# A change to a kernel

A Trainium2 kernel in Tile for eight cores. Each change is traced through the code before it is run; then its result is given, and at the end why.

## The inputs

From the reference program:

~~~python
kernel_name = 'mk_prb_d1_jaxref_r4_c28868'
~~~

The reference program's inputs, by name, type and shape, before any split over the cores:

~~~text
L0_attn_x: bfloat16 [4, 512, 512]
L0_attn_Wq: bfloat16 [512, 512]
L0_attn_bq: bfloat16 [512]
L0_attn_Wk: bfloat16 [512, 512]
L0_attn_bk: bfloat16 [512]
L0_attn_Wv: bfloat16 [512, 512]
L0_attn_bv: bfloat16 [512]
L0_attn_Wo: bfloat16 [512, 512]
L0_attn_bo: bfloat16 [512]
L0_ffn_gate_cp: bfloat16 [8134]
L0_ffn_up_cp: bfloat16 [8134]
L0_ffn_down_cp: bfloat16 [8134]
~~~

## The kernel

This version passes the check below.

~~~python
import numpy as np
import ml_dtypes
import concourse.bass as bass
from concourse import mybir
from concourse.libnrt import ArmIdentity, get_dma_mask_from_physical
BF = mybir.dt.bfloat16
F32 = mybir.dt.float32
I32 = mybir.dt.int32
AF = mybir.ActivationFunctionType
OP = mybir.AluOpType
ET = mybir.EngineType
AX = mybir.AxisListType
NCTRL = 8134
NB, BQ, NTAP = 52, 20, 6
KR = BQ * NTAP
XW = 1024
PADL = 16
SAFE = 60.0
QS = float(1.0 / np.sqrt(32.0))
GROUPS = [list(range(8))]
UNITS = {4: (0, 0, 4), 5: (0, 4, 8), 6: (1, 0, 4), 7: (1, 4, 6), 8: (1, 6, 8)}
NARM = 128
KOFF = [0, 512, 896, 1152]
def input_shard_spec():
    return {
        "L0_attn_x": (("core_b", "hbm"), None, None),
        "L0_attn_Wq": (None, "core_a"),
        "L0_attn_Wk": (None, "core_a"),
        "L0_attn_Wv": (None, "core_a"),
        "L0_attn_Wo": ("core_a", None),
        "L0_attn_bq": ("core_a",),
        "L0_attn_bk": ("core_a",),
        "L0_attn_bv": ("core_a",),
    }
def _xq(ql):
    return (ql // 140) * 139 + ql % 140
def _spline_tables():
    n = 2048 * 512
    t = np.linspace(0.0, NCTRL - 1.0, n, dtype=np.float64)
    i = np.clip(np.floor(t).astype(np.int64), 0, NCTRL - 2)
    f = (t - i).astype(np.float32).astype(np.float64)
    f2, f3 = f * f, f * f * f
    co = np.stack([0.5 * (-f + 2 * f2 - f3), 0.5 * (2 - 5 * f2 + 3 * f3),
                   0.5 * (f + 4 * f2 - 3 * f3), 0.5 * (-f2 + f3)])
    idx = np.stack([np.clip(i + k, 0, NCTRL - 1) for k in (-1, 0, 1, 2)])
    nt = np.zeros((8, BQ, NTAP, NB, 128), np.float64)
    base = []
    ql = np.arange(1024)
    x = _xq(ql)
    pp = np.arange(128)
    for c in range(8):
        s = (1024 * c + ql)[:, None] * 128 + pp[None, :]
        ix = idx[:, s] - x[None, :, None]
        lo = int(ix.min())
        assert ix.max() - lo < NTAP, (c, lo, ix.max())
        base.append(lo)
        for k in range(4):
            np.add.at(nt, (c, (ql % BQ)[:, None], ix[k] - lo, (ql // BQ)[:, None], pp[None, :]), co[k][s])
    assert min(base) + PADL >= 0
    assert max(base) + NTAP + XW <= NCTRL + PADL
    return nt.reshape(8, KR, NB * 128).astype(ml_dtypes.bfloat16), base
SLOPE = 2.0 ** (-0.5 * (np.arange(16) + 1))
def _attn_tables():
    out = np.zeros((8, 128, 40), np.float32)
    for c in range(8):
        half = c // 4
        for g in range(2):
            for qt in range(4):
                for h in range(4):
                    out[c, :, g * 16 + qt * 4 + h] = SLOPE[half * 8 + g * 4 + h] * (384 - 128 * qt)
        out[c, :, 32] = 1.0 / 16 if half else 1.0
        for h in range(4):
            out[c, 32 * h, 36 + h] = 1.0
    return out
def _bf(a):
    return np.asarray(a, np.float32).astype(ml_dtypes.bfloat16)
def _shift_tables():
    out = np.zeros((8, 128, 2, 512), ml_dtypes.bfloat16)
    q = np.arange(512)
    for c in range(8):
        for g in range(2):
            for h in range(4):
                sl = SLOPE[c // 4 * 8 + g * 4 + h]
                hi = _bf(sl)
                lo = _bf(sl - np.float32(hi))
                o = out[c, 32 * h:32 * h + 32, g]
                o[0] = _bf(-sl * (q - 511.0))
                for r in range(1, 16):
                    o[r] = _bf((q % 128) // 8 == r - 1)
                o[16] = o[18] = hi
                o[17] = o[19] = lo
    return out
def _aug_tables():
    out = np.zeros((32, 4, 2, 128), np.float32)
    k = np.arange(128)
    out[0] = 1.0
    for r in range(1, 16):
        out[r, :, 0, :] = np.where(k >= 8 * r, -30000.0, 0.0)
    for kt in range(4):
        out[16:18, kt] = 128.0 * kt - 512.0
        out[18:20, kt] = k + 1.0
    return np.tile(_bf(out), (4, 1, 1, 1))
def _const_tables():
    out = np.zeros((128, 128 + BQ * 2 + 128 + 32), np.float32)
    out[:, 0:128] = np.eye(128)
    for r in range(KR):
        out[r, 128 + r // NTAP] = 1.0
        out[r, 128 + BQ + r // NTAP] = 0.5
    out[:, 168:296] = 1.0
    a = np.arange(128)
    out[:, 296:328] = a[:, None] // 32 == np.arange(32)[None, :] % 4
    return _bf(out)
def kernel(tc, ins, outs):
    nc = tc.nc
    x_d = ins["L0_attn_x"]
    wq_d, wk_d, wv_d, wo_d = (ins["L0_attn_W" + s] for s in "qkvo")
    bq_d, bk_d, bv_d, bo_d = (ins["L0_attn_b" + s] for s in "qkvo")
    cps = [ins["L0_ffn_%s_cp" % s] for s in ("gate", "up", "down")]
    out_d = outs[0].rearrange("b s d -> (b s) d")
    nt_np, base = _spline_tables()
    NTD = nc.inline_tensor(nt_np, name="spline_nt")
    ATD = nc.inline_tensor(_attn_tables(), name="attn_tab")
    STD = nc.inline_tensor(_shift_tables(), name="shift_tab")
    GTD = nc.inline_tensor(_aug_tables(), name="aug_tab")
    CTD = nc.inline_tensor(_const_tables(), name="const_tab")
    for c in range(8):
        assert (c * 65066 + 883) // 64 == base[c] + PADL
    sb = tc.sbuf_pool(name="sb", bufs=1)
    psF = tc.psum_pool(name="psF", bufs=2)
    psC = tc.psum_pool(name="psC", bufs=2)
    dr = tc.tile_pool(name="dr", bufs=1, space=bass.MemoryType.DRAM)
    wk = tc.sbuf_pool(name="wkp", bufs=3)
    with sb as sb, psF as psF, psC as psC, dr as dr, wk as wkp, tc.manual_schedule():
        phase = {}
        def open_banks(bufs):
            if phase:
                phase["cm"].__exit__(None, None, None)
            phase["cm"] = tc.psum_pool(name="psA%d" % len(phase), bufs=bufs)
            phase["pool"] = phase["cm"].__enter__()
            phase[len(phase)] = None
        def bank1(name):
            return phase["pool"].tile([128, 512], F32, name=name, tag="A")
        def bank4(name):
            return phase["pool"].tile([128, 4, 512], F32, name=name, tag="A")
        def bankF(name):
            return psF.tile([128, 512], F32, name=name, tag="F")
        def bankC(name):
            return psC.tile([128, 512], F32, name=name, tag="C")
        cpad = dr.tile([2 * PADL + 3 * NCTRL], BF, name="cpad")
        def cpd(w):
            return dict(out=cpad[PADL + w * NCTRL:PADL + (w + 1) * NCTRL].rearrange("(a b) -> a b", a=14), in_=cps[w][:].rearrange("(a b) -> a b", a=14))
        warm = sb.tile([128, 512], BF, name="warm")
        nc.vector.memset(warm[:], 0.0)
        x_sb = sb.tile([128, 4, 512], BF, name="x_sb")
        xr = x_d[0].rearrange("(t p) f -> p t f", p=128)
        wsb = {}
        for nm_, d in (("q", wq_d), ("k", wk_d), ("v", wv_d)):
            wsb[nm_] = sb.tile([128, 4, 256], BF, name="w" + nm_)
        actw = sb.tile([128, 2], F32, name="actw")
        eps = sb.tile([128, 1], F32, name="eps")
        nc.vector.memset(eps[:], 1e-5)
        for t in range(4):
            (nc.scalar if t % 2 else nc.sync).dma_start(out=x_sb[:, t, :], in_=xr[:, t, :])
        nc.scalar.activation(actw[:, 0:1], warm[:, 0:1], AF.Sqrt)
        for w in range(3):
            nc.gpsimd.dma_start(**cpd(w))
        ends, pads = cpad[0:PADL], cps[0][0:PADL]
        nc.scalar.dma_start(out=bass.AP(tensor=ends.tensor, offset=ends.offset, ap=[[PADL + 3 * NCTRL, 2], [1, PADL]]),
                            in_=bass.AP(tensor=pads.tensor, offset=pads.offset, ap=[[0, 2], [1, PADL]]))
        ct = sb.tile([128, 328], BF, name="ct")
        nc.sync.dma_start(out=ct[:], in_=CTD[:])
        ident, rmask, rmaskh, ones = ct[:, 0:128], ct[0:KR, 128:148], ct[0:KR, 148:168], ct[:, 168:296]
        hsel = ct[:, 296:328]
        pid = nc.sync.partition_id()
        bqk = sb.tile([128, 4], BF, name="bqk")
        nc.gpsimd.dma_start(out=wsb["q"][:], in_=wq_d[:].rearrange("(c p) n -> p c n", p=128))
        cpx = sb.tile([KR, 3, XW], BF, name="cpx")
        off = nc.sync.snap((pid * 65066 + 883) // 64)
        nt = sb.tile([KR, NB, 128], BF, name="nt")
        def ntload(a, b):
            nc.sync.dma_start(out=nt[:, a:b, :].rearrange("p a b -> p (a b)"),
                              in_=NTD[bass.ds(pid, 1), :, a * 128:b * 128].rearrange("a p f -> (a p) f"))
        bvb = sb.tile([128, 256], BF, name="bvb")
        nc.sync.dma_start(out=wsb["k"][:], in_=wk_d[:].rearrange("(c p) n -> p c n", p=128))
        nc.sync.dma_start(out=bqk[:, 0:2], in_=bq_d[:].rearrange("(g p) -> p g", p=128))
        nc.sync.dma_start(out=bqk[:, 2:4], in_=bk_d[:].rearrange("(g p) -> p g", p=128))
        srcw = cpad[bass.ds(off, 2 * NCTRL + XW)]
        for w in range(3):
            nc.sync.dma_start(out=cpx[:, w, :], in_=bass.AP(tensor=srcw.tensor, offset=srcw.offset + w * NCTRL, ap=[[0, BQ], [1, NTAP], [1, XW]]))
        nc.sync.dma_start(out=wsb["v"][:], in_=wv_d[:].rearrange("(c p) n -> p c n", p=128))
        ntload(0, 24)
        nc.sync.dma_start(out=bvb[:], in_=bv_d[:].unsqueeze(0).to_broadcast([128, 256]))
        ntload(24, 40)
        ntload(40, 52)
        at = sb.tile([128, 40], F32, name="at")
        nc.sync.dma_start(out=at[:], in_=ATD[bass.ds(pid, 1), :, :].rearrange("a p f -> (a p) f"))
        nm = sb.tile([128, 2, 512], BF, name="nm")
        nc.sync.dma_start(out=nm[:], in_=STD[bass.ds(pid, 1), :, :, :].rearrange("a p g f -> (a p) g f"))
        aug = sb.tile([128, 4, 2, 128], BF, name="aug")
        nc.sync.dma_start(out=aug[:], in_=GTD[:])
        bob = sb.tile([128, 512], BF, name="bob")
        nc.sync.dma_start(out=bob[:], in_=bo_d[:].unsqueeze(0).to_broadcast([128, 512]))
        wo = sb.tile([128, 2, 512], BF, name="wo")
        nc.sync.dma_start(out=wo[:], in_=wo_d[:].rearrange("(g p) n -> p g n", p=128))
        pidv = nc.vector.partition_id()
        halfv = pidv // 4
        def warmup(n):
            wp = bankC("wp")
            for _ in range(n):
                nc.tensor.matmul(wp[:], lhsT=warm[:, 0:128], rhs=warm[:], start=True, stop=True)
        gu = [sb.tile([128, 2, 2, 4, 128], BF, name="gu%d" % i) for i in range(1, 4)]
        dw = sb.tile([128, 8, 512], BF, name="dw")
        rb = [sb.tile([128, 512], BF, name="rb%d" % i) for i in range(2)]
        ob = [[sb.tile([128, k, 256], BF, name="ob%d%d" % (i, k)) for k in (3, 4)] for i in range(4)]
        warmup(8)
        arms = {a.logical: a for a in (ArmIdentity(k, n=NARM) for k in range(NARM))}
        def mask(a, b):
            return get_dma_mask_from_physical(a.pa.phys, b.pa.phys)
        def bits(m):
            return bin(m).count("1")
        def send(arm, peer, dst, src, sem):
            cc.remote_dma(dst, src, remote_sem=sem, pid=peer.pa.pnc, routing_id=peer.pa.rid, dma_engine_mask=mask(arm, peer))
        bqf = sb.tile([128, 4], F32, name="bqf")
        st = sb.tile([128, 4, 6], F32, name="st")
        mv = sb.tile([128, 4, 2], F32, name="mv")
        ve = sb.tile([128, 4], F32, name="ve")
        rs = sb.tile([128, 4], F32, name="rs")
        xn = sb.tile([128, 4, 512], BF, name="xn")
        xnT = sb.tile([128, 4, 512], BF, name="xnT")
        def stats(t):
            nc.vector.bn_stats(st[:, t, :], x_sb[:, t, :])
        def aggr(t):
            nc.vector.bn_aggr(mv[:, t, :], st[:, t, :])
        def rstd(t):
            nc.scalar.activation(ve[:, t:t + 1], mv[:, t, 1:2], AF.Sqrt, bias=eps[:])
        def recs(t):
            nc.vector.reciprocal(rs[:, t:t + 1], ve[:, t:t + 1])
        def norm(t):
            nc.vector.tensor_scalar(xn[:, t, :], x_sb[:, t, :], mv[:, t, 0:1], rs[:, t:t + 1], op0=OP.subtract, op1=OP.mult)
        def xpose(t):
            tp = psF.tile([128, 4, 128], BF, name="tp", tag="F")
            for c in range(4):
                nc.tensor.transpose(tp[:, c, :], xn[:, t, c * 128:(c + 1) * 128], ident)
            nc.scalar.copy(xnT[:, :, t * 128:(t + 1) * 128], tp[:])
        cc_cm = tc.collective(replica_groups=GROUPS, shared_outs=[t[:] for t in gu + [dw] + rb] + [o[:] for p in ob for o in p], sems=14)
        cc = cc_cm.__enter__()
        wt = sb.tile([128, 512], F32, name="wt")
        nc.gpsimd.iota(wt[:], pattern=[[1, 512]], base=-511, channel_multiplier=0, allow_small_or_imprecise_dtypes=True)
        nc.gpsimd.affine_select(wt[:, 384:512], wt[:, 384:512], pattern=[[-1, 128]], compare_op=OP.is_ge, fill=-3e7, base=0, channel_multiplier=1)
        qT = sb.tile([128, 2, 512], BF, name="qT")
        kT = sb.tile([128, 2, 512], BF, name="kT")
        v = sb.tile([128, 4, 256], BF, name="v")
        R = sb.tile([KR, NB, 3, BQ], BF, name="R")
        wgu = sb.tile([128, 2, 2, 4, 128], BF, name="wgu")
        wd8 = sb.tile([128, 2, 4, 512], BF, name="wd8")
        M = sb.tile([128, 2, 4, 4], F32, name="M")
        Mt = sb.tile([128, 4, 4, 32], BF, name="Mt")
        P = [sb.tile([128, 4, 1280], BF, name="P%d" % g) for g in range(2)]
        ctx = sb.tile([128, 2, 2, 2, 128], BF, name="ctx")
        pq = []
        def qq(t):
            if t == 0:
                pq.extend(bankC("pq") for _ in range(2))
            for g in range(2):
                for c in range(4):
                    nc.tensor.matmul(pq[g][:, t * 128:(t + 1) * 128], lhsT=wsb["q"][:, c, g * 128:(g + 1) * 128], rhs=xnT[:, c, t * 128:(t + 1) * 128],
                                     start=c == 0, stop=c == 3)
            if t == 3:
                for g in range(2):
                    nc.scalar.activation(qT[:, g, :], pq[g][:], AF.Identity, bias=bqf[:, g:g + 1], scale=QS)
        pk = []
        def kk(t):
            if t == 0:
                pk.extend(bank1("pk") for _ in range(2))
            for g in range(2):
                for c in range(4):
                    nc.tensor.matmul(pk[g][:, t * 128:(t + 1) * 128], lhsT=wsb["k"][:, c, g * 128:(g + 1) * 128], rhs=xnT[:, c, t * 128:(t + 1) * 128],
                                     start=c == 0, stop=c == 3)
            if t == 3:
                nc.scalar.activation(kT[:, 0, :], pk[0][:], AF.Identity, bias=bqf[:, 2:3])
                nc.vector.tensor_scalar(kT[:, 1, :], pk[1][:], bqf[:, 3:4], None, op0=OP.add)
        pvs = {}
        def vv(t):
            t2, tt = t // 2, t % 2
            if tt == 0:
                pvs[t2] = bank1("pv")[:].rearrange("p (a b) -> p a b", a=2)
            for c in range(4):
                nc.tensor.matmul(pvs[t2][:, tt, :], lhsT=xnT[:, c, t * 128:(t + 1) * 128], rhs=wsb["v"][:, c, :], start=c == 0, stop=c == 3)
        def vev(t2):
            nc.vector.tensor_tensor(v[:, t2 * 2:t2 * 2 + 2, :], pvs[t2], bvb[:].unsqueeze(1).to_broadcast([128, 2, 256]), op=OP.add)
        def masks(w):
            m = rmaskh if w == 2 else rmask
            i0 = cpx[:, w, 0:973]
            i0 = bass.AP(tensor=i0.tensor, offset=i0.offset, ap=[list(i0.ap[0]), [139, 7], [20, 7], [1, 20]])
            nc.vector.tensor_tensor(R[:, 0:49, w, :].rearrange("p (g b) q -> p g b q", g=7), i0,
                                    m.unsqueeze(1).unsqueeze(1).to_broadcast([KR, 7, 7, BQ]), op=OP.mult)
            nc.vector.tensor_tensor(R[:, 49:51, w, :], cpx[:, w, 973:1013].rearrange("p (b q) -> p b q", b=2),
                                    m.unsqueeze(1).to_broadcast([KR, 2, BQ]), op=OP.mult)
            nc.vector.tensor_tensor(R[:, 51, w, 0:4], cpx[:, w, 1013:1017], m[:, 0:4], op=OP.mult)
        spl = {}
        def spline(bk):
            ps = spl[bk] = bank1("ps")[:, 0:480].rearrange("p (w q) -> p w q", w=3)
            nq = 160 if bk < 6 else 64
            for b8 in range(8):
                b = bk * 8 + b8
                if b >= NB:
                    break
                m = min(BQ, nq - b8 * BQ)
                nc.tensor.matmul(ps[:, :, b8 * BQ:b8 * BQ + m], lhsT=nt[:, b, :], rhs=R[:, b, :, 0:m], start=True, stop=True)
        def splineg(bk, act):
            nq = 160 if bk < 6 else 64
            o0, no = bk * 40, nq // 4
            lo = o0
            while lo < o0 + no:
                hi = min(o0 + no, (lo // 128 + 1) * 128)
                dst, src = wgu[:, lo // 128, :, :, lo % 128:lo % 128 + hi - lo], spl[bk][:, 0:2, (lo - o0) * 4:(hi - o0) * 4].rearrange("p w (o c) -> p w c o", c=4)
                (nc.scalar.copy if act else nc.vector.tensor_copy)(dst, src)
                lo = hi
        def splined(bk, act):
            nq = 160 if bk < 6 else 64
            dst = wd8[:, :, 0, :].rearrange("p h (i o) -> p h i o", i=8)[:, :, :, bk * 10:bk * 10 + nq // 16]
            src = spl[bk][:, 2, 0:nq].rearrange("p (o h i) -> p h i o", h=2, i=8)
            (nc.scalar.copy if act else nc.vector.tensor_copy)(dst, src)
        def smax(g, qt):
            kw = (qt + 1) * 128
            s2 = bank4("s2")
            for h in range(4):
                r = slice(32 * h, 32 * h + 32)
                nc.tensor.matmul(s2[:, h, 0:kw], lhsT=qT[r, g, qt * 128:qt * 128 + 128], rhs=kT[r, g, 0:kw], start=True, stop=True)
            for h in range(4):
                full = wkp.tile([128, 512], F32, name="full")
                nc.vector.scalar_tensor_tensor(full[:, 0:kw], wt[:, 512 - kw:512], float(SLOPE[g * 4 + h]), s2[:, h, 0:kw], op0=OP.mult, op1=OP.add)
                nc.vector.reduce_max(M[:, g, qt, h:h + 1], full[:, 0:kw], axis=AX.X)
        def nmx(g):
            nc.vector.memset(Mt[:], 0.0)
            nc.vector.tensor_tensor(Mt[:, :, :, 0], at[:, g * 16:g * 16 + 16].rearrange("p (a b) -> p a b", a=4), M[:, g], op=OP.subtract)
            tp = phase["pool"].tile([128, 4, 1024], BF, name="tpm", tag="A")[:, :, 0:128]
            for qt in range(4):
                nc.tensor.transpose(tp[:, qt, :], Mt[:, qt].rearrange("p a b -> p (a b)"), ident)
            for h in range(4):
                r = slice(32 * h, 32 * h + 1)
                nc.vector.tensor_copy(nm[r, g, :].rearrange("p (a b) -> p a b", a=4), tp[r])
        def sexp(g, kt):
            n = 512 - kt * 128
            s1 = bank4("s1")
            for h in range(4):
                r = slice(32 * h, 32 * h + 32)
                nc.tensor.matmul(s1[:, h, 0:n], lhsT=kT[r, g, kt * 128:kt * 128 + 128], rhs=qT[r, g, kt * 128:512], start=True, stop=False)
            for h in range(4):
                r = slice(32 * h, 32 * h + 32)
                nc.tensor.matmul(s1[:, h, 0:128], lhsT=aug[r, kt, 0, :], rhs=nm[r, g, kt * 128:kt * 128 + 128], start=False, stop=kt == 3)
            if kt < 3:
                for h in range(4):
                    r = slice(32 * h, 32 * h + 32)
                    nc.tensor.matmul(s1[:, h, 128:n], lhsT=aug[r, kt, 1, :], rhs=nm[r, g, kt * 128 + 128:512], start=False, stop=True)
            nc.scalar.activation(P[g][:, :, KOFF[kt]:KOFF[kt] + n], s1[:, :, 0:n], AF.Exp)
            dg = P[g][:, :, KOFF[kt]:KOFF[kt] + 128]
            nc.gpsimd.affine_select(dg, dg, pattern=[[0, 4], [1, 128]], compare_op=OP.is_ge, fill=0.0, base=0, channel_multiplier=-1)
        pcl = {}
        def av(g, kt):
            n = 512 - kt * 128
            if kt == 0:
                pcl[g] = (bankC("pc"), bankC("pl"))
            pc, pl = pcl[g]
            for h in range(4):
                r = slice(32 * h, 32 * h + 32)
                nc.tensor.matmul(pc[r, kt * 128:512], lhsT=v[:, kt, (g * 4 + h) * 32:(g * 4 + h) * 32 + 32], rhs=P[g][:, h, KOFF[kt]:KOFF[kt] + n],
                                 start=kt == 0, stop=kt == 3)
            for h in range(4):
                r = slice(32 * h, 32 * h + 32)
                nc.tensor.matmul(pl[r, kt * 128:512], lhsT=ones[:, 0:32], rhs=P[g][:, h, KOFF[kt]:KOFF[kt] + n], start=kt == 0, stop=kt == 3)
        rds = {}
        def recip(g):
            dt_ = sb.tile([128, 16, 32], F32, name="dt%d" % g)
            nc.vector.transpose(dt_[:].rearrange("p a b -> p (a b)"), pcl[g][1][:])
            rds[g] = dt_
        def recip2(g):
            dt_ = rds[g]
            rf = sb.tile([128, 16], F32, name="rf%d" % g)
            rds[g] = sb.tile([128, 512], F32, name="rd%d" % g)
            nc.vector.reciprocal(rf[:], dt_[:, :, 0])
            nc.vector.tensor_copy(dt_[:], rf[:].unsqueeze(2).to_broadcast([128, 16, 32]))
            nc.vector.transpose(rds[g][:], dt_[:].rearrange("p a b -> p (a b)"))
        def ctxo(g, half):
            po = halfv if half else 1 - halfv
            c = slice(half * 256, half * 256 + 256)
            nc.vector.tensor_tensor(ctx[:, g, :, bass.ds(po, 1), :].rearrange("p s a t -> p s (a t)"), pcl[g][0][:, c].rearrange("p (s t) -> p s t", s=2),
                                    rds[g][:, c].rearrange("p (s t) -> p s t", s=2), op=OP.mult)
        sq = sb.tile([128, 2, 2, 512], BF, name="sq")
        def square(eng, w, g):
            eng.tensor_tensor(sq[:, w, g, :], (qT, kT)[w][:, g, :], (qT, kT)[w][:, g, :], op=OP.mult)
        def norms():
            pn = bankC("pn")
            for i in range(4):
                w, g = i // 2, i % 2
                nc.tensor.matmul(pn[32 * i:32 * i + 32, :], lhsT=hsel, rhs=sq[:, w, g, :], start=True, stop=True)
            return pn
        def nmax(pn):
            mx = sb.tile([128, 1], BF, name="mx")
            nc.vector.reduce_max(mx[:], pn[:], axis=AX.X)
            return mx
        fq = {}
        def flag(pn, mx):
            nc.tensor.matmul(pn[0:1, 0:128], lhsT=mx[:], rhs=ident, start=True, stop=True)
            fq["row"] = sb.tile([1, 128], F32, name="row")
            nc.vector.tensor_copy(fq["row"][:], pn[0:1, 0:128])
        def flag2():
            bnd = sb.tile([1, 1], F32, name="bnd")
            jk = sb.tile([1, 64], F32, name="jk")
            row = fq["row"]
            nc.vector.tensor_tensor_reduce(out=jk[:], in0=row[:, 0:64], in1=row[:, 64:128], scale=1.0, scalar=0.0, op0=OP.mult, op1=OP.max, accum_out=bnd[:])
            fl = sb.tile([1, 1], I32, name="fl")
            nc.vector.tensor_scalar(fl[:], bnd[:], SAFE * SAFE, None, op0=OP.is_gt)
            return fl
        def true_max(fl):
            unsafe = nc.values_load(fl[0:1, 0:1], engines=(ET.PE, ET.DVE))
            with tc.If(unsafe == 1, preferred_fallthrough_block=False):
                for g in range(2):
                    for qt in range(4):
                        smax(g, qt)
                    nmx(g)
        def sendgu():
            for arm in tc.SwitchCoreId([ET.Pool], n=NARM):
                for i in range(1, 4):
                    peer = arms[arm.logical ^ i]
                    send(arm, peer, gu[i - 1][:], wgu[:], cc.sems[i - 1])
                for i in range(1, 4):
                    cc.wait_inc(cc.sems[i - 1], bits(mask(arms[arm.logical ^ i], arm)), acquire=[gu[i - 1][:]])
        v8 = wd8[:].rearrange("p h d (u v f) -> p h d u v f", u=2, v=2)
        def spread(d):
            if d == 1:
                for e in range(2):
                    nc.gpsimd.tensor_copy(v8[:, :, 1, :, e], v8[:, :, 0, :, 1 - e])
            else:
                for e in range(2):
                    nc.gpsimd.tensor_copy(v8[:, :, d, e], v8[:, :, d - 2, 1 - e])
        def senddw():
            inc = cc.remote_dma_broadcast_einops(dw[:], wd8[:].rearrange("p a b f -> p (a b) f"), remote_sem=cc.sems[3], rearrange="R p S f -> S p R f")
            cc.wait_inc(cc.sems[3], inc, acquire=[dw[:]])
        it_sb = sb.tile([128, 2, 8, 2, 128], BF, name="it_sb")
        xo = sb.tile([128, 4, 2, 2, 128], BF, name="xo")
        xb = sb.tile([128, 2, 512], F32, name="xb")
        its = {}
        def ffn(i, w, post=True):
            if i < 4:
                ks, rhs = range(2 * i, 2 * i + 2), xo[:, :, 0].rearrange("p c a b -> p c (a b)")
            else:
                po, a, b = UNITS[i]
                ks, rhs = range(a, b), xo[:, :, 1, po]
            n = 256 if i < 4 else 128
            pt = psC.tile([128, len(ks), n], F32, name="pgu", tag="C") if i >= 7 and w == 1 else psF.tile([128, len(ks), n], F32, name="pgu", tag="F")
            for j, k in enumerate(ks):
                for c in range(4):
                    nc.tensor.matmul(pt[:, j, :], lhsT=(gu[k // 2 - 1] if k > 1 else wgu)[:, k % 2, w, c, :],
                                     rhs=rhs[:, c], start=c == 0, stop=c == 3)
            if post:
                ffnpost(i, w, pt)
            return pt
        def ffnpost(i, w, pt):
            if i < 4:
                ks, dst, n = range(2 * i, 2 * i + 2), it_sb[:, 0, 2 * i:2 * i + 2].rearrange("p k a b -> p k (a b)"), 256
            else:
                po, a, b = UNITS[i]
                ks, dst, n = range(a, b), it_sb[:, 1, a:b, po], 128
            if w == 0:
                th = wkp.tile([128, len(ks), n], F32, name="th")
                nc.scalar.activation(th[:], pt[:], AF.Tanh, scale=0.5)
                sg = wkp.tile([128, len(ks), n], BF, name="sg")
                nc.vector.scalar_tensor_tensor(sg[:], th[:], 1.0, pt[:], op0=OP.add, op1=OP.mult)
                its[i] = sg
            else:
                nc.vector.tensor_tensor(dst, its[i][:], pt[:], op=OP.mult)
        part = sb.tile([128, 2, 512], BF, name="part")
        mine = [sb.tile([128, 512], BF, name="mine%d" % i) for i in range(2)]
        accs = {}
        def oproj(st_, po, lo=0, hi=512, start=False, stop=False):
            if start:
                accs[st_, po, lo] = bank1("acc")[:, 0:hi - lo]
            for g in range(2):
                nc.tensor.matmul(accs[st_, po, lo], lhsT=ctx[:, g, st_, po, :], rhs=wo[:, g, lo:hi], start=start and g == 0, stop=stop and g == 1)
        def down(st_, po, lo=0, hi=512, ks=range(8), start=False, stop=False):
            if start:
                accs[st_, po, lo] = bank1("acc")[:, 0:hi - lo]
            for k in ks:
                nc.tensor.matmul(accs[st_, po, lo], lhsT=it_sb[:, st_, k, po, :], rhs=dw[:, lo // 64:hi // 64, k * 64:(k + 1) * 64],
                                 start=start and k == ks[0], stop=stop and k == ks[-1])
        def pcopy(st_):
            nc.scalar.copy(part[:, st_, :], accs[st_, 0, 0])
        def addpart(st_):
            nc.vector.tensor_tensor(xb[:, st_, :], xb[:, st_, :], rb[st_][:], op=OP.add)
        def final(st_, lo, hi):
            nc.vector.tensor_tensor(mine[st_][:, lo:hi], accs[st_, 1, lo], xb[:, st_, lo:hi], op=OP.add)
        def exchange(parts, halves=()):
            for arm in tc.SwitchCoreId([ET.Pool], n=NARM):
                r = arm.logical % 8
                root, peer = arms[arm.logical - r], arms[arm.logical ^ 4]
                for n, s_, lo, hi in parts if r else ():
                    far = r // 4
                    send(arm, root, ob[n][far][:, r - (4 if far else 1), :], mine[s_][:, lo:hi], cc.sems[6 + 2 * n + far])
                for s_ in halves:
                    send(arm, peer, rb[s_][:], part[:, s_, :], cc.sems[4 + s_])
                for s_ in halves:
                    cc.wait_inc(cc.sems[4 + s_], bits(mask(peer, arm)), acquire=[rb[s_][:]])
                if r == 0:
                    for n, s_, lo, hi in parts:
                        for far, ks in ((0, range(1, 4)), (1, range(4, 8))):
                            cc.wait_inc(cc.sems[6 + 2 * n + far], sum(bits(mask(arms[arm.logical + k], root)) for k in ks), acquire=[ob[n][far][:]])
        def store(parts):
            with tc.If(pid == 0):
                for n, st_, lo, hi in parts:
                    dst = out_d.rearrange("(r t p) f -> p r t f", r=8, t=2)[:, :, st_, lo:hi]
                    nc.sync.dma_start(out=dst[:, 0], in_=mine[st_][:, lo:hi])
                for n, st_, lo, hi in parts:
                    dst = out_d.rearrange("(r t p) f -> p r t f", r=8, t=2)[:, :, st_, lo:hi]
                    nc.sync.dma_start(out=dst[:, 2:8:2], in_=ob[n][0][:])
                    nc.sync.dma_start(out=dst[:, 1:8:2], in_=ob[n][1][:])
        def xos(half):
            po = halfv if half else 1 - halfv
            nc.vector.tensor_copy(xo[:, :, :, bass.ds(po, 1), :].rearrange("p c s a t -> p c s (a t)"), xnT[:, :, half * 256:half * 256 + 256].rearrange("p c (s t) -> p c s t", s=2))
        def xbias():
            nc.vector.tensor_tensor(xb[:], x_sb[:, bass.ds(halfv * 2, 2), :], bob[:].unsqueeze(1).to_broadcast([128, 2, 512]), op=OP.add)
        open_banks(4)
        stats(0)
        aggr(0)
        rstd(0)
        stats(1)
        aggr(1)
        rstd(1)
        recs(0)
        norm(0)
        xpose(0)
        stats(2)
        aggr(2)
        recs(1)
        norm(1)
        rstd(2)
        xpose(1)
        stats(3)
        aggr(3)
        recs(2)
        norm(2)
        rstd(3)
        qq(0)
        qq(1)
        recs(3)
        norm(3)
        xpose(2)
        nc.vector.tensor_scalar(bqf[:, 0:2], bqk[:, 0:2], QS, None, op0=OP.mult)
        nc.vector.tensor_copy(bqf[:, 2:4], bqk[:, 2:4])
        kk(0)
        xpose(3)
        kk(1)
        xos(0)
        for w in range(3):
            masks(w)
        qq(2)
        qq(3)
        square(nc.gpsimd, 0, 1)
        nc.gpsimd.tensor_scalar(wt[:], wt[:], at[:, 32:33], None, op0=OP.mult)
        xos(1)
        square(nc.vector, 0, 0)
        kk(2)
        kk(3)
        square(nc.vector, 1, 0)
        square(nc.vector, 1, 1)
        nc.scalar.activation(actw[:, 1:2], warm[:, 0:1], AF.Exp)
        for t in range(4):
            vv(t)
        vev(0)
        pn = norms()
        mx = nmax(pn)
        vev(1)
        for bk in range(3):
            spline(bk)
        flag(pn, mx)
        fl = flag2()
        splineg(0, True)
        splined(0, True)
        splineg(1, False)
        splined(1, False)
        splineg(2, True)
        splined(2, True)
        for bk in (3, 4):
            spline(bk)
        splineg(3, False)
        splined(3, False)
        splineg(4, True)
        for bk in (5, 6):
            spline(bk)
        splineg(5, False)
        splineg(6, True)
        sendgu()
        splined(5, False)
        splined(4, True)
        splined(6, True)
        p0 = [ffn(0, w, post=False) for w in range(2)]
        open_banks(1)
        true_max(fl)
        spread(1)
        spread(2)
        for w in range(2):
            ffnpost(0, w, p0[w])
        sexp(0, 0)
        spread(3)
        sexp(0, 1)
        av(0, 0)
        ffn(1, 0)
        sexp(0, 2)
        av(0, 1)
        ffn(1, 1)
        sexp(0, 3)
        senddw()
        av(0, 2)
        ffn(4, 0)
        sexp(1, 0)
        av(0, 3)
        recip(0)
        ffn(4, 1)
        recip2(0)
        ffn(6, 0)
        ctxo(0, 0)
        ctxo(0, 1)
        sexp(1, 1)
        ffn(6, 1)
        ffn(2, 0)
        sexp(1, 2)
        av(1, 0)
        ffn(2, 1)
        sexp(1, 3)
        av(1, 1)
        ffn(3, 0)
        av(1, 2)
        av(1, 3)
        recip(1)
        ffn(3, 1)
        recip2(1)
        ffn(5, 0)
        ctxo(1, 0)
        ctxo(1, 1)
        ffn(5, 1)
        xbias()
        open_banks(4)
        for st_ in range(2):
            down(st_, 0, start=True)
            oproj(st_, 0, stop=True)
            pcopy(st_)
        exchange([], (0, 1))
        addpart(0)
        for lo, hi in ((0, 256), (256, 512)):
            oproj(0, 1, lo, hi, start=True)
            down(0, 1, lo, hi, stop=True)
            final(0, lo, hi)
        early = [(0, 0, 0, 256), (1, 0, 256, 512)]
        exchange(early)
        store(early)
        addpart(1)
        ffn(7, 0)
        ffn(7, 1)
        ffn(8, 0)
        ffn(8, 1)
        oproj(1, 1, 0, 256, start=True)
        down(1, 1, 0, 256, range(8), stop=True)
        oproj(1, 1, 256, 512, start=True)
        down(1, 1, 256, 512, range(8), stop=True)
        final(1, 0, 256)
        final(1, 256, 512)
        last = [(2, 1, 0, 256), (3, 1, 256, 512)]
        exchange(last)
        store(last)
        phase["cm"].__exit__(None, None, None)
        cc_cm.__exit__(None, None, None)
~~~

## The check

Each version is built for the chip and then run in the instruction-level simulator with its race detector on. The run must end, and the outputs must be finite and agree with the reference within bounds. A version can fail by a data race, a semaphore race, a deadlock, NaN or inf, wrong values, a read of memory that it has not written, or a refusal by the build. The simulator fills memory that was never written with NaN and refuses most reads of bytes that still belong to an earlier tile. Tile gives a tile its slot at its first write; tiles of one tag take their slots in the order in which the code first writes them, while other ready work may be reordered; a deadlock over slots is found when the kernel is built.

## Change 1, to the kernel above

~~~diff
--- before.py
+++ after.py
@@ -187,10 +187,11 @@
         srcw = cpad[bass.ds(off, 2 * NCTRL + XW)]
         for w in range(3):
             nc.sync.dma_start(out=cpx[:, w, :], in_=bass.AP(tensor=srcw.tensor, offset=srcw.offset + w * NCTRL, ap=[[0, BQ], [1, NTAP], [1, XW]]))
+        ntload(0, 16)
         nc.sync.dma_start(out=wsb["v"][:], in_=wv_d[:].rearrange("(c p) n -> p c n", p=128))
-        ntload(0, 24)
+        ntload(16, 32)
         nc.sync.dma_start(out=bvb[:], in_=bv_d[:].unsqueeze(0).to_broadcast([128, 256]))
-        ntload(24, 40)
+        ntload(32, 40)
         ntload(40, 52)
         at = sb.tile([128, 40], F32, name="at")
         nc.sync.dma_start(out=at[:], in_=ATD[bass.ds(pid, 1), :, :].rearrange("a p f -> (a p) f"))
@@ -241,7 +242,7 @@
             tp = psF.tile([128, 4, 128], BF, name="tp", tag="F")
             for c in range(4):
                 nc.tensor.transpose(tp[:, c, :], xn[:, t, c * 128:(c + 1) * 128], ident)
-            nc.scalar.copy(xnT[:, :, t * 128:(t + 1) * 128], tp[:])
+            (nc.vector.tensor_copy if t == 2 else nc.scalar.copy)(xnT[:, :, t * 128:(t + 1) * 128], tp[:])
         cc_cm = tc.collective(replica_groups=GROUPS, shared_outs=[t[:] for t in gu + [dw] + rb] + [o[:] for p in ob for o in p], sems=14)
         cc = cc_cm.__enter__()
         wt = sb.tile([128, 512], F32, name="wt")
@@ -283,7 +284,7 @@
         def vv(t):
             t2, tt = t // 2, t % 2
             if tt == 0:
-                pvs[t2] = bank1("pv")[:].rearrange("p (a b) -> p a b", a=2)
+                pvs[t2] = bankC("pv")[:].rearrange("p (a b) -> p a b", a=2)
             for c in range(4):
                 nc.tensor.matmul(pvs[t2][:, tt, :], lhsT=xnT[:, c, t * 128:(t + 1) * 128], rhs=wsb["v"][:, c, :], start=c == 0, stop=c == 3)
         def vev(t2):
@@ -299,7 +300,7 @@
             nc.vector.tensor_tensor(R[:, 51, w, 0:4], cpx[:, w, 1013:1017], m[:, 0:4], op=OP.mult)
         spl = {}
         def spline(bk):
-            ps = spl[bk] = bank1("ps")[:, 0:480].rearrange("p (w q) -> p w q", w=3)
+            ps = spl[bk] = (bankC if bk == 5 else bank1)("ps")[:, 0:480].rearrange("p (w q) -> p w q", w=3)
             nq = 160 if bk < 6 else 64
             for b8 in range(8):
                 b = bk * 8 + b8
@@ -544,97 +545,100 @@
         qq(1)
         recs(3)
         norm(3)
+        nc.scalar.activation(actw[:, 1:2], warm[:, 0:1], AF.Exp)
         xpose(2)
         nc.vector.tensor_scalar(bqf[:, 0:2], bqk[:, 0:2], QS, None, op0=OP.mult)
         nc.vector.tensor_copy(bqf[:, 2:4], bqk[:, 2:4])
         kk(0)
         xpose(3)
         kk(1)
-        xos(0)
         for w in range(3):
             masks(w)
         qq(2)
         qq(3)
         square(nc.gpsimd, 0, 1)
-        nc.gpsimd.tensor_scalar(wt[:], wt[:], at[:, 32:33], None, op0=OP.mult)
-        xos(1)
+        xos(0)
         square(nc.vector, 0, 0)
         kk(2)
         kk(3)
         square(nc.vector, 1, 0)
         square(nc.vector, 1, 1)
-        nc.scalar.activation(actw[:, 1:2], warm[:, 0:1], AF.Exp)
-        for t in range(4):
-            vv(t)
+        xos(1)
+        for bk in range(2):
+            spline(bk)
+        splineg(0, True)
+        splined(0, True)
+        vv(0)
+        vv(1)
         vev(0)
+        splineg(1, True)
+        splined(1, True)
+        for bk in (2, 3):
+            spline(bk)
+        splineg(2, True)
         pn = norms()
         mx = nmax(pn)
+        vv(2)
+        vv(3)
+        flag(pn, mx)
+        splineg(3, False)
+        splined(2, True)
+        splined(3, True)
+        fl = flag2()
+        for bk in (4, 6):
+            spline(bk)
         vev(1)
-        for bk in range(3):
-            spline(bk)
-        flag(pn, mx)
-        fl = flag2()
-        splineg(0, True)
-        splined(0, True)
-        splineg(1, False)
-        splined(1, False)
-        splineg(2, True)
-        splined(2, True)
-        for bk in (3, 4):
-            spline(bk)
-        splineg(3, False)
-        splined(3, False)
+        spline(5)
         splineg(4, True)
-        for bk in (5, 6):
-            spline(bk)
-        splineg(5, False)
-        splineg(6, True)
+        splineg(6, False)
+        splineg(5, True)
         sendgu()
-        splined(5, False)
-        splined(4, True)
+        nc.gpsimd.tensor_scalar(wt[:], wt[:], at[:, 32:33], None, op0=OP.mult)
+        splined(4, False)
         splined(6, True)
-        p0 = [ffn(0, w, post=False) for w in range(2)]
+        splined(5, True)
+        p0 = ffn(0, 0, post=False)
         open_banks(1)
         true_max(fl)
+        ffnpost(0, 0, p0)
         spread(1)
         spread(2)
-        for w in range(2):
-            ffnpost(0, w, p0[w])
         sexp(0, 0)
         spread(3)
+        ffn(0, 1)
+        ffn(1, 0)
         sexp(0, 1)
         av(0, 0)
-        ffn(1, 0)
+        ffn(1, 1)
         sexp(0, 2)
         av(0, 1)
-        ffn(1, 1)
+        ffn(4, 0)
         sexp(0, 3)
         senddw()
         av(0, 2)
-        ffn(4, 0)
+        ffn(4, 1)
         sexp(1, 0)
         av(0, 3)
         recip(0)
-        ffn(4, 1)
+        ffn(6, 0)
         recip2(0)
-        ffn(6, 0)
         ctxo(0, 0)
         ctxo(0, 1)
+        ffn(6, 1)
         sexp(1, 1)
-        ffn(6, 1)
         ffn(2, 0)
+        ffn(2, 1)
         sexp(1, 2)
         av(1, 0)
-        ffn(2, 1)
+        ffn(3, 0)
         sexp(1, 3)
         av(1, 1)
-        ffn(3, 0)
+        ffn(3, 1)
         av(1, 2)
         av(1, 3)
         recip(1)
-        ffn(3, 1)
+        ffn(5, 0)
         recip2(1)
-        ffn(5, 0)
         ctxo(1, 0)
         ctxo(1, 1)
         ffn(5, 1)
~~~

### Trace

1. Hunks in order.
 - Sync queue: `ntload(0, 24)`, `(24, 40)` become `(0, 16)`, `(16, 32)`, `(32, 40)`. The first now stands ahead of the `wsb["v"]` load.
 - `xpose`: the `t == 2` evacuation of `tp` (tag F) moves to Vector.
 - `vv`: `pv` moves from tag A to tag C.
 - `spline`: the bk 5 tile moves to tag C.
 - Main sequence: the dummy Exp comes earlier. `xos`, the splines, `vv`, `norms`, `flag` and the `wt` scaling move, and several copies change engine. Only `ffn(0, 0)` is issued before `open_banks(1)`. The ffn units sit at other places between the `sexp` and `av` calls.

2. Coverage of `nt`. The ranges 0–16, 16–32, 32–40 and 40–52 are disjoint and fill NB = 52. For `ntload(0, 16)` the destination is [120, 2048] and the source is columns 0 to 2048 of row `pid`, so the shapes agree. `pid` and `nt` are both defined above the moved call. `spline(0)` reads blocks 0–7, `spline(2)` 16–23, `spline(5)` 40–47 and `spline(6)` 48–51. Each read depends through tile tracking on the load that covers it. No block is left unwritten.

3. `xpose(2)` on Vector. Is the operand legal? `tp` is a bf16 PSUM tile and `xnT` is bf16 SBUF. The Trainium skill's PSUM page lets VectorE read PSUM at any dtype, and the narrow-write limit concerns PSUM outputs only. On the Vector queue it follows `norm(3)` and precedes the `bqf` operations. It needs the transposes of `xn[:, 2]`, which `norm(2)` wrote earlier on the same queue. The F ring runs tp0, tp1, tp2 (after the ACT copy of tp0), tp3 (after the copy of tp1). The first ffn tile takes tp2's slot after the Vector copy. No instruction ahead of that copy waits on it, so no cycle forms.

4. The dummy Exp stands after `rstd(3)`, the last Sqrt. `actw[:, 1:2]` has no other reader or writer, and `warm` is set by the first memset. Later ACT work is Identity, copy, Tanh and Exp. Nothing numeric changes.

5. Tag C, two slots, in order of first write: wp, pq0, pq1, pv0, pn, pv1, ps5, pc0, pl0, pc1, pl1, then the `pgu` tiles of ffn 7 and 8 with w = 1.
 - pv0 (`vv(0)`) needs pq0, which the ACT activation in `qq(3)` releases. That is issued before.
 - pn needs pq1, released in the same place.
 - pv1 (`vv(2)`) needs pv0. `vev(0)` reads it, and stands before `norms()`.
 - ps5 needs pn. Its last reader is `nc.vector.tensor_copy(fq["row"][:], pn[0:1, 0:128])` in `flag`, placed after `vv(3)` and before `spline(5)`.
 - pc0 needs pv1, read by `vev(1)`. pl0 needs ps5, read by `splineg(5, True)` and `splined(5, True)`. All precede `av(0, 0)`.
 Could PE stand at ps5 while Vector needs later PE work to copy the row? The row copy needs the flag matmul, which needs `mx` and comes after `vv(3)` on PE. Vector before it holds `vev(0)` and `nmax`, fed by earlier PE work. The order is acyclic.

6. Tag A, four slots: pk0, pk1, ps0, ps1, ps2, ps3, ps4, ps6. ps2 and ps3 replace pk0 and pk1, which `kk(3)` evacuates. ps4 replaces ps0, whose readers `splineg(0, True)` and `splined(0, True)` are already issued. ps6 replaces ps1, read by `splineg(1, True)` and `splined(1, True)` before `spline(2)`. `open_banks(1)` needs ps2, ps3, ps4 and ps6 free. The calls `splineg(2)`, `splined(2)`, `splineg(3)`, `splined(3)`, `splineg(4)`, `splined(4, False)`, `splineg(6, False)` and `splined(6, True)` all stand above it. Bank count is 4 + 2 + 2 = 8 as before.

7. Accumulation in the new `pv` bank. `vv(0)` opens and closes columns 0–255 in four matmuls, then `vv(1)` does the same for 256–511. The second start clears bits for the whole bank, but the first group has ended and its data stay. `flag` writes `pn` with start and stop set, after `nmax` read it; the tracked write-after-read orders this. ACT and Vector both read ps3, ps4 and ps6. The Tile tracker serializes two engines on one bank of a tensor, so no collision remains there.

8. Is `wgu` complete before `sendgu()`? The splineg calls above it are 0, 1, 2, 3, 4, 6, 5: all seven. The splined calls are 0, 1, 2, 3 before it and 4, 6, 5 after it, all ahead of `spread(1)`. `wd8[:, :, 0]` is therefore whole when Pool copies it, and `senddw` still follows `spread(3)`.

9. The `wt` scaling now follows `sendgu()` on Pool. Its writers, iota and `affine_select`, precede it, and `at` is loaded. The only reader is `smax`, inside `true_max`, later in code order, so the scaled value is still the one read. Could Pool's wait for `gu` stall across cores? Each peer's send needs its own splineg copies, and none of those waits on `wt` or on `true_max`. Every send in an arm also precedes that arm's waits. If the branch is not taken, nothing uses `wt`. How waits inside the `If` are emitted is not printed, but a Pool-to-Vector dependency into this branch existed already.

10. `xos(0)` and `xos(1)`, moved after the masks and squares, read `xnT` written by all four xposes. They still precede `ffn(0, 0)`. `square` calls follow `qq(3)` and `kk(3)`, and `norms` follows all four squares. `bqf` precedes both evacuations.

11. `p0`. It is now a tile, passed as `ffnpost(0, 0, p0)`, which matches the signature. That call sets `its[0]`; `ffn(0, 1)` then runs its own post with w = 1 and reads `its[0]`. Slots in F: p0, `ffn(0, 1)`, then `ffn(1, 0)` in p0's slot, which Tanh and the Vector product have released in issue order. Each later unit runs w = 0 then w = 1 with no other unit's first half between, so three `sg` slots suffice.

12. Attention interleave. The single four-bank `s1` slot is freed by the Exp of each `sexp` before the next one's matmuls. `ffn(1, 0)` ahead of `sexp(0, 1)` reads `gu[0]`, acquired by `sendgu`; that arrival needs no later PE work. `av(1, 0)` needs pc0 and pl0: `recip(0)` frees pl0 and `ctxo(0, 1)` frees pc0, both earlier. `recip2(0)` precedes both ctxo calls. Units 0, 1, 4, 6, 2, 3, 5 are all done before `down(0, 0)`, and `down(1, 0)` needs po = 0 units 4 and 5, both present. Units 7 and 8 still precede `down(1, 1)`.

13. Weighing. No fault was found. The riskiest new access is `spline(5)` writing a tag C slot last used by `pn`; the row copy in `flag`, issued before it, closes that. The remaining doubt is the unprinted treatment of the `wt` dependency into the `If`. The forecast is a pass.

Verdict before the run: it passes the check (chance of passing: 88 in 100).

### Result

The version passed the check.

## Why change 1 passed

A near version read memory that it had not written, or went out of bounds:

~~~text
concourse.bass_interp.WorkerFailure: Worker process crashed during simulation: 1 (exit code 1), 2 (exit code 1), 3 (exit code 1), 4 (exit code 1), 5 (exit code 1), 6 (exit code 1), 7 (exit code 1), 8 (exit code 1)
Worker 1 raised RuntimeError: Attempt to read data for sbuf tensor xo_213 (id: 58) accessed memory that's partially uninitialized
(The other workers' errors are in this exception's `raised`, and on stderr.)
~~~

From that version to this one:

~~~diff
--- before.py
+++ after.py
@@ -564,4 +564,5 @@
         square(nc.vector, 1, 0)
         square(nc.vector, 1, 1)
+        xos(1)
         for bk in range(2):
             spline(bk)
@@ -601,5 +602,4 @@
         true_max(fl)
         ffnpost(0, 0, p0)
-        xos(1)
         spread(1)
         spread(2)
~~~

The place that the near version broke is `xo`. The matmuls of `ffn(0, 0)` take `rhs` from `xo[:, :, 0]` with `(a b)` merged, so they need both values of the half index. Each `xos` call fills one: `po = halfv if half else 1 - halfv`. Both calls must therefore come before `p0 = ffn(0, 0, post=False)`.

In this version `xos(0)` follows `square(nc.gpsimd, 0, 1)`, and `xos(1)` follows `square(nc.vector, 1, 1)`, ahead of the first `spline`. Both are in time.

In the near version `xos(1)` stood after `ffnpost(0, 0, p0)`, behind the matmuls. Half `halfv` was then unwritten when read, while `xos(0)` had filled the other half. The message, "sbuf tensor xo_213 ... partially uninitialized", fits exactly. It names the tensor but not the reader; `ffn(0, 0)` is likely, being the first reader of `xo` in the code.

The rule comes from the code's order and the message: dependency tracking cannot supply a write that the code places after the read.

The new tag C order holds as well. `spline(5)` takes the slot of `pn`, whose last read, `nc.vector.tensor_copy(fq["row"][:], pn[0:1, 0:128])`, is issued earlier.

On a chip. No chip run of this version is shown, and a pass in the simulator leaves that open.

The trace in hindsight. The forecast was right. Step 10 decided it with "still precede `ffn(0, 0)`", though it did not say that both halves are read, and step 13 ranked the `pn` slot as riskier.

Step 10 is false in "moved after the masks and squares": `xos(0)` precedes three of the four squares. Its "`square` calls follow `qq(3)` and `kk(3)`" is false too: both `qT` squares come before `kk(3)`; only the two `kT` squares follow it.

Step 9 is false in "Pool's wait for `gu`": these `cc.wait_inc` calls execute nothing and hold no engine; later accesses of `gu` wait.

Its doubt about the `wt` dependency into the `If` rested on unprinted lines. The pass settles it for the build and this run; whether the branch was taken is not shown.

To carry over. When a change moves producers that each fill one half of a tile, find the first consumer that reads the whole tile and check that every half is written above it in code order.
